# A change to a kernel

A Trainium2 kernel in Tile. Each change is traced through the code before it is run; then its result is given, and at the end why.

## The inputs

From the reference program:

~~~python
kernel_name = 'mk_xattn_seq_d2_seqx_r2_b4c051'
~~~

The reference program's inputs, by name, type and shape:

~~~text
x: float32 [4, 1024, 512]
ctx_1024: float32 [4, 64, 512]
L0_xattn_Wq_s: float32 [16, 512, 32]
L0_xattn_bq_s: float32 [16, 32]
L0_xattn_Wk_s: float32 [16, 512, 32]
L0_xattn_bk_s: float32 [16, 32]
L0_xattn_Wv_s: float32 [16, 512, 32]
L0_xattn_bv_s: float32 [16, 32]
L0_xattn_W1: float32 [512, 512]
L0_xattn_b1: float32 [512]
L0_xattn_g1: float32 [512]
L0_xattn_be1: float32 [512]
L0_xattn_Wq_c: float32 [16, 512, 32]
L0_xattn_bq_c: float32 [16, 32]
L0_xattn_Wk_c: float32 [16, 512, 32]
L0_xattn_bk_c: float32 [16, 32]
L0_xattn_Wv_c: float32 [16, 512, 32]
L0_xattn_bv_c: float32 [16, 32]
L0_xattn_W2: float32 [512, 512]
L0_xattn_b2: float32 [512]
L0_xattn_g2: float32 [512]
L0_xattn_be2: float32 [512]
L0_xattn_g3: float32 [512]
L0_xattn_be3: float32 [512]
L0_xattn_Wf1: float32 [512, 2048]
L0_xattn_bf1: float32 [2048]
L0_xattn_Wf2: float32 [2048, 512]
L0_xattn_bf2: float32 [512]
L1_xattn_Wt: float32 [512, 512]
L1_xattn_bt: float32 [512]
L1_xattn_Wv: float32 [512, 512]
L1_xattn_bv: float32 [512]
L1_xattn_Wg: float32 [512, 1024]
L1_xattn_bg: float32 [512]
L1_xattn_gamma: float32 [512]
L1_xattn_beta: float32 [512]
~~~

## The kernel

This version passes the check below. Parts that the changes do not touch are left out, as marked.

~~~python
import math
from contextlib import ExitStack
import concourse.bass as bass
import concourse.tile as tile
from concourse import mybir
from concourse._compat import with_exitstack
from concourse.masks import make_identity
F32 = mybir.dt.float32
FR = mybir.dt.float32r
AF = mybir.ActivationFunctionType
ALU = mybir.AluOpType
AX = mybir.AxisListType
PSUM = bass.MemoryType.PSUM
DRAM = bass.MemoryType.DRAM
P = 128
B, T, C, H = 4, 1024, 512, 16
# ... lines 17 to 19 left out
NC = C // P
NF = FF // P
TG = 512
NJ = TG // P
NG = T // TG
NT = T // P
# ... lines 26 to 31 left out
Z = {'eb0': ['st', 's', 'st'], 'eb1': ['s', 'st'], 'tn': 0, 'alf': 30, 'spf': 2, 'vo': 0, 'ring': 5, 'rq': 'scalar', 'pf': 30, 'gt': 0, 'ge': ['vector', 'scalar', 'gpsimd'], 'gw': 1, 'chain': [(0, 0), (0, 1)], 'wst': 1, 'p4f': 0.75, 'sp0': 1, 'a0': 1.5, 'dv1': [1, 3, 5, 7], 'sn': 0, 'stay2': 4, 'jm': 2, 'banks': ['tp', 'tp', 'mm', 'mm'], 'tail': 'g0 S g1 D t4 t5 g2 t6 t7 g3 g4 g5 g6 g7', 'za': [0, 0, 0, 0, 0, 0, 0, 1], 'ba': [0, 0, 0, 0, 0, 1, 1, 1], 'hp': 500, 'grp': 2, 'grp0': 0, 'lag': 1, 's': 4, 'f': 0, 'st': 3, 'av': 1, 'tpm': 's', 'den': 'st', 'main': 1.0, 'ahead0': 1.5, 'ahead1': 1.5, 'phi0': 10, 'phi1': 10, 'dv': [], 'mp': 2, 'ahead_l': 1.5, 'spread': 1, 'amg': 1, 'amt': 1, 'sa1': 1, 'w2l': 0, 'a2k': 16, 'a2': 5, 'a2s': 4, 'xp': 12, 'late': [0.38, 0.25, 0.12, 0.25], 'tpl': 6, 'fill': 1.0, 'so0': 10, 'so1': 20, 'so2': 0, 'den_at': 0, 'o3': [0, 3, 1, 2], 'o9': [0, 7, 1, 6, 2, 5, 4, 3], 'o5': [0, 5, 1, 4, 2, 3], 'o7': [0, 7, 2, 1, 3, 6, 4, 5], 'val': {(0, 1): (1, 0), (1, 1): (0, 1), (2, 0): (1, 1)}, 'lat': [0.2, 1.0, 0], 'pt': 7, 'per': 1, 'den_add': 'p', 'dve': 1}
# ... lines 33 to 36 left out
def raw(ap):
    return ap.bitcast(F32)
@with_exitstack
def decoder_then_fusion(ctx: ExitStack, tc: tile.TileContext, x, ctxT, cols, rows,
# ... lines 41 to 45 left out
    dram = ctx.enter_context(tc.tile_pool(name="dram", bufs=1, space=DRAM))
    def chunks(w):
        return w.rearrange("(c p) n -> p c n", p=P)
    def load_row(pool, name, eng=None):
        i = ROWS.index(name)
        t = pool.tile([P, C], F32, tag=f"row_{name}", name=f"row_{name}")
        (eng or nc.scalar).dma_start(t, rows[i : i + 1, :].to_broadcast([P, C]))
        return t
    def split(hi, lo, src, uid, lo_eng=None):
        latest["hi"] = nc.scalar.copy(hi, src).ins
        (lo_eng or nc.vector).tensor_tensor(lo, src, hi, ALU.subtract)
    def split_biased(hi, lo, src, bias):
        nc.scalar.activation(hi, src, AF.Identity, bias=bias)
        nc.vector.scalar_tensor_tensor(lo, src, bias, hi, ALU.add, ALU.subtract)
    def products(ps, a, b, n_terms, a_at, b_at, begun=False):
        last = n_terms - 1
        for c in range(n_terms):
            for k, (i, j) in enumerate(((0, 0), (0, 1), (1, 0))):
                nc.tensor.matmul(ps, a_at(a[i], c), b_at(b[j], c), start=not begun and c == 0 and k == 0,
                                 stop=c == last and k == 2)
    def product_steps(psum_of, a, b, a_at, b_at, width, end, bias=None):
        held = {}
# ... lines 68 to 71 left out
                    nc.tensor.matmul(held["ps"], *bias(), start=True, stop=False)
            for k, (i, j) in enumerate(((0, 0), (0, 1), (1, 0))):
                nc.tensor.matmul(held["ps"], a_at(a()[i], c), b_at(b()[j], c),
                                 start=not bias and c == 0 and k == 0, stop=c == NC - 1 and k == 2)
# ... lines 76 to 83 left out
        speed = [v for v, s in zip(speed or [1.0] * len(streams), streams) if s]
        sooner = [v for v, s in zip(sooner or [0] * len(streams), streams) if s]
        streams = [s for s in streams if s]
        left = [sum(t for t, _ in s) or 1 for s in streams]
        total, at = list(left), [0] * len(streams)
# ... lines 89 to 99 left out
    def behind(*engines):
        stack = ExitStack()
        for eng in engines:
            last = next(i for i in reversed(nc.cur_bb.bb.instructions) if i.engine == eng.engine)
            stack.enter_context(tc.issue_after(last))
        return stack
    ident = const.tile([P, P], F32, tag="ident", name="ident")
# ... lines 107 to 117 left out
    def col(name, c):
        at = COL_AT[name] + c
        return colv[:, at : at + 1]
# ... lines 121 to 126 left out
        rstd = small.tile([P, 1], F32, tag="rstd", name=f"rstd_{uid}")
        nc.gpsimd.tensor_scalar(rstd, mv[:, 1:2], 1.0, EPS, ALU.mult, ALU.add)
        latest["rstd"] = nc.gpsimd.tensor_tensor(rstd, rstd, neg_half, ALU.pow).ins
        return mv[:, 0:1], rstd
    def normalise(dst, src, uid):
        mean, rstd = moments(src, uid)
        nc.vector.tensor_scalar(dst, src, mean, rstd, ALU.subtract, ALU.mult)
    groups = [(b, n) for b in range(B) for n in range(NG)]
    def dram_tiles(name, keys, shape):
        return {k: dram.tile(shape, F32, tag=f"{name}_{'_'.join(map(str, k))}",
                             name=f"{name}_{'_'.join(map(str, k))}") for k in keys}
# ... lines 138 to 144 left out
    x2_dram = dram_tiles("x2", tiles_all, [P, C])
    x3_dram = dram_tiles("x3", tiles_all, [P, C])
    wm_dram = dram.tile([P, 2, NC, C], F32, tag="wm_d", name="wm_d")
    side_dram = dram.tile([3, B, C], F32, tag="side_d", name="side_d")
# ... lines 149 to 153 left out
        src = part.rearrange("p c (b s) -> p c b s", s=S)
# ... lines 155 to 158 left out
        src = t.rearrange("p (n r d) -> p n r d", r=2, d=DH)
# ... lines 160 to 171 left out
    def invert_steps(b, n, eng=nc.scalar):
        flat = "h (a t) -> (h a) t"
        held = {}
        def load():
            held["dens"] = small.tile([P, H * TG // P], F32, tag="dens", name=f"dens_x{b}_{n}", bufs=2)
            eng.dma_start(held["dens"], den_dram[b, n].rearrange(flat, t=H * TG // P))
# ... lines 178 to 187 left out
            def load():
                held["low"] = pool.tile([P, C], FR, tag="chunk", name=f"{name}_l_{c}", bufs=slots)
                nc.scalar.dma_start(raw(held["low"]), chunks(w)[:, c, :])
# ... lines 191 to 202 left out
        parts = [pool.tile([P, NC, C], FR, tag=f"{name}{k}", name=f"{name}{k}") for k in range(2)]
# ... lines 204 to 226 left out
        side = every(chunks(WvT), wgv, wt)
# ... lines 228 to 230 left out
        held = {}
# ... lines 232 to 235 left out
        def halve(pool, name, tag, c):
            if c == 0:
                held[name] = [pool.tile([P, NC, C], FR, tag=f"{tag}{k}", name=f"{name}{k}") for k in range(2)]
            hi, lo = held[name]
            stream.take(lambda src: split(hi[:, c], lo[:, c], src, f"{name}_{c}"))
# ... lines 241 to 247 left out
            out_row = rows_pool.tile([P, C], F32, tag="side", name=f"side_{uid}", bufs=2)
# ... lines 249 to 262 left out
            def step(c):
                if c == 0:
                    held["ps"] = psum(f"psp_{uid}")[:m]
                stream.take(lambda w: nc.tensor.matmul(held["ps"], held[a][:, c, :], w, start=c == 0, stop=c == NC - 1))
                if c == NC - 1:
                    put(held["ps"], m, bias, dst, uid)
# ... lines 269 to 322 left out
            def turn():
                ps = psum("pvt")
                for o in range(NC):
                    nc.tensor.transpose(ps[:, o * B : (o + 1) * B], held["row_v"][:B, o * P : (o + 1) * P],
                                        ident[:B, :B])
                vpT = rows_pool.tile([P, NC, B], F32, tag="vpT", name="vpT")
                nc.vector.tensor_copy(vpT.rearrange("p c b -> p (c b)"), ps[:, : NC * B])
                held["vpT"] = vpT
# ... lines 331 to 342 left out
    def self_attention(ph):
# ... lines 344 to 352 left out
        ptp = ph.enter_context(tc.tile_pool(name="pt_a", reuse_waits="tile", bufs=Z["pt"]))
        ps_s = ph.enter_context(tc.tile_pool(name="ps_s", reuse_waits="tile", bufs=Z["s"], space=PSUM))
        ps_st = ph.enter_context(tc.tile_pool(name="ps_st", reuse_waits="tile", bufs=Z["st"], space=PSUM)) if Z["st"] else None
        ps_av = ph.enter_context(tc.tile_pool(name="ps_av", reuse_waits="tile", bufs=Z["av"], space=PSUM))
        ps_f = ph.enter_context(tc.tile_pool(name="ps_f", reuse_waits="tile", bufs=Z["f"], space=PSUM)) if Z["f"] else None
        ps_of = {"s": (ps_s, "s"), "st": (ps_st, "st") if ps_st else (ps_s, "s"), "f": (ps_f, "f"), "av": (ps_av, "av")}
        ring = ph.enter_context(tc.tile_pool(name="ring_a", reuse_waits="tile", bufs=1))
# ... lines 360 to 362 left out
        wp = fronts_of.enter_context(tc.tile_pool(name="w_a", reuse_waits="tile", bufs=4))
        xp = fronts_of.enter_context(tc.tile_pool(name="xp_a", reuse_waits="tile", bufs=4))
        xnp = fronts_of.enter_context(tc.tile_pool(name="xn_a", reuse_waits="tile", bufs=1))
# ... lines 366 to 379 left out
        ones = cst.tile([P, DH], F32, tag="ones", name="ones")
# ... lines 381 to 390 left out
        xn = {}
# ... lines 392 to 394 left out
            def load(j):
                i = n * NJ + j
                t = xp.tile([P, C], F32, tag="x", name=f"x_{b}_{i}")
                nc.sync.dma_start(t, x[b, i * P : (i + 1) * P, :])
                normalise(t, t, f"{uid}_{j}")
                hs.append(t)
# ... lines 401 to 425 left out
        slices = {}
# ... lines 427 to 445 left out
            def load():
                if n == 0:
                    ws["v"] = weight_slice("v", half, C // 2)
            def end(ps, j):
                v = outp.tile([P, C // 2], F32, tag="vout", name=f"vout_{b}_{n}_{half}_{j}")
                nc.scalar.copy(v, ps)
                nc.sync.dma_start(v_dram[b,][:, n * NJ + j, half * (C // 2) : (half + 1) * (C // 2)], v)
# ... lines 453 to 463 left out
                def load(which=which):
                    if n == 0:
                        ws[which, g] = weight_slice(which, g, P)
# ... lines 467 to 517 left out
            def begin():
                held["top"] = small.tile([P, HG, NJ, NG], F32, tag="top", name=f"top_{u}", bufs=2)
                held["least"] = small.tile([P, HG, NJ], F32, tag="least", name=f"least_{u}", bufs=2)
# ... lines 521 to 567 left out
                st = ps_of["st"][0].tile([P, m, w], F32, tag=ps_of["st"][1], name=f"st_{u}_{kb}_{r}")
# ... lines 569 to 629 left out
                def end():
                    dens = outp.tile([P, TG], F32, tag="dens", name=f"dens_{u}", bufs=1)
                    nc.scalar.copy(dens, den)
                    for n in range(NG):
                        if shared := columns(tiles, n):
                            nc.sync.dma_start(den_dram[b, n][g * HG : (g + 1) * HG, shared[1]],
                                              dens[::DH, shared[0]])
# ... lines 637 to 653 left out
        pieces = []
# ... lines 655 to 679 left out
        pieces[AHEAD] = pieces[2] + pieces[3] + loads(2, 0) + pieces[AHEAD][:k]
        early_banks[:] = ["s"]
        current = []
        def switch(name):
            def step():
                while current:
                    current.pop().__exit__(None, None, None)
                if name:
                    current.append(tc.tile_pool(name=name, bufs=1, reuse_waits="tile"))
                    step.pool = current[-1].__enter__()
            step.tile = lambda *a, **kw: step.pool.tile(*a, **kw)
            return step
        def late_steps():
            rows_pool = ph.enter_context(tc.tile_pool(name="rows_a", bufs=1, reuse_waits="tile"))
# ... lines 694 to 696 left out
            for name, part, wait in [parts[i] for i in ((0, 2, 1) if Z["vo"] else (0, 1, 2))]:
# ... lines 698 to 700 left out
                if Z["spread"]:
                    part = [(wait * 10000 / lead, f) for _, f in part[:lead]] + part[lead:]
                else:
                    part.insert(lead, (wait * 10000, lambda: None))
# ... lines 705 to 710 left out
        def in_turn(step):
            with behind(nc.scalar, nc.vector):
                step()
# ... lines 714 to 716 left out
        for i, pair in enumerate(split_steps(ring, Z["ring"])):
            apart(2 * NC + i, *pair)
        pieces[Z["pf"]].append((0, prefetch))
        for i, step in enumerate(clear_steps(mask[:, : HG * S])):
# ... lines 721 to 723 left out
        begun = []
# ... lines 725 to 751 left out
        first, others, end = tail()
# ... lines 753 to 757 left out
    def cross_attention(ph):
        def pool(name, bufs=1, **kw):
            return ph.enter_context(tc.tile_pool(name=f"{name}_x", bufs=bufs, reuse_waits="tile", **kw))
        w1p, rowp, hp, wqp, xnp, wts = pool("w1"), pool("row"), pool("hp", 4), pool("wq"), pool("xn"), pool("wts")
        sap, avp, xp = pool("sa", side="right"), pool("av", 2, side="right"), pool("xp", Z["xp"], side="right")
        ps_mm = ph.enter_context(tc.tile_pool(name="ps_mm_x", reuse_waits="tile", bufs=3, space=PSUM))
        ps_tp = ph.enter_context(tc.tile_pool(name="ps_tp_x", reuse_waits="tile", bufs=1, space=PSUM))
        ps_av = ph.enter_context(tc.tile_pool(name="ps_av_x", reuse_waits="tile", bufs=2, space=PSUM))
        ps_sc = ph.enter_context(tc.tile_pool(name="ps_sc_x", reuse_waits="tile", bufs=2, space=PSUM))
        def psum(name):
            return ps_mm.tile([P, TG], F32, tag="mm", name=name)
# ... lines 769 to 778 left out
        ptp = ph.enter_context(tc.tile_pool(name="pt_x", reuse_waits="tile", bufs=3))
        big = ph.enter_context(tc.tile_pool(name="big_x", reuse_waits="tile", bufs=1))
        def parts_of(name, uid, bufs=1):
# ... lines 782 to 785 left out
        def self_parts(b, n):
            uid = f"x{b}_{n}"
            def begin():
                if b == B - 1:
                    for step in invert_steps(b, n, nc.sync):
                        step()
                sas[b, n] = parts_of("qT", uid, 2) if Z["sa1"] and (b, n) == groups[1] else parts_of("sa", uid)
            def divide(g):
                inv = avp.tile([P, TG], F32, tag="inv", name=f"inv_{uid}_{g}")
                src = inv_dram[b, n].rearrange("(g r) t -> g r t", r=HG)
# ... lines 796 to 804 left out
        def self_end(b, n):
            uid = f"x{b}_{n}"
            xs, hs, held = [], [], {}
            def load(j):
                i = n * NJ + j
                t = xp.tile([P, C], F32, tag="x", name=f"x_{uid}_{j}")
                nc.sync.dma_start(t, x[b, i * P : (i + 1) * P, :])
                if (b, n) not in BY_ROWS:
                    nc.gpsimd.tensor_tensor(t, t, b1, ALU.add)
                xs.append(t)
# ... lines 815 to 820 left out
            def turn(c):
# ... lines 822 to 824 left out
                xn = held["xn"]
                tp = psum(f"tpn_{uid}_{c}")
# ... lines 827 to 833 left out
            loads = [(0, lambda j=j: load(j)) for j in range(NJ)]
# ... lines 835 to 840 left out
            turns = [(TG, lambda c=c: turn(c)) for c in range(NC)]
# ... lines 842 to 848 left out
        def cross(b, n):
            xs, qT = state[b, n]
# ... lines 851 to 853 left out
            def scores(j, half):
# ... lines 855 to 865 left out
                if half:
                    nc.vector.tensor_scalar(top, top, QSCALE, None, ALU.mult)
                    for h in range(HH):
                        nc.scalar.activation(pr[:, h], sc[:, h], AF.Exp, scale=-QSCALE,
                                             bias=top[:, h : h + 1], accum_out=den[:, h : h + 1])
# ... lines 871 to 878 left out
            def turn(j, half):
                uid = f"c{b}_{n * NJ + j}_{half}"
                pr = held.pop((j, half)).rearrange("p h s -> p (h s)")
                tp = ps_tp.tile([P, TG], F32, tag="tp", name=f"tpp_{uid}")
# ... lines 883 to 907 left out
            def project(j):
                return product_steps(lambda: ps_av.tile([P, C], F32, tag="av", name=f"po_c{b}_{n * NJ + j}"),
# ... lines 910 to 927 left out
        ends = [self_end(*at) for at in groups] + [([], [], [], [])] * 3
# ... lines 929 to 935 left out
        def load_context(b):
            eng = nc.sync if b else nc.scalar
# ... lines 938 to 940 left out
        gate = ExitStack()
        k = Z["a2k"]
        run(ends[1][1][:k])
        if Z["a2"] == 5:
# ... lines 945 to 948 left out
            if Z["gt"] == 1:
                gate = behind(*(getattr(nc, e) for e in Z["ge"]))
# ... lines 951 to 953 left out
        if Z["gt"] == 2:
            gate = behind(*(getattr(nc, e) for e in Z["ge"]))
        w2 = []
# ... lines 957 to 967 left out
                run(ends[2][0])
            run(ends[1][2])
        for k, at in enumerate(groups):
            later = list(ends[k + 1][3]) + ends[k + 2][2]
            for i, step in enumerate(ends[k + 3][0]):
                later.insert(2 * i, step)
            steps = cross(*at)
# ... lines 975 to 1136 stand in the diff
            cp = coupling[b]
# ... lines 1138 to 1154 stand in the diff
            nc.vector.tensor_scalar(rw, rw, inv, None, ALU.mult)
            rows_at["rw"] = rw
            for k, name in enumerate(("vision", "vgate")):
# ... lines 1158 to 1183 stand in the diff
            rw = rows_at["rw"][:, i : i + 1]
            nc.vector.scalar_tensor_tensor(gate, rows_at["vgate"], rw, gate, ALU.mult, ALU.add)
            nc.scalar.activation(gate, gate, AF.Sigmoid)
            nc.vector.scalar_tensor_tensor(gate, gate, rw, rows_at["vision"], ALU.mult, ALU.mult)
            nc.vector.tensor_tensor(gate, gate, z, ALU.add)
            mean, rstd = moments(gate, f"o{b}_{i}")
            if by == "P":
                shift = small.tile([P, 1], F32, tag="shift", name=f"shift_o{b}_{i}", bufs=2)
                nc.gpsimd.tensor_scalar(shift, mean, rstd, -1.0, ALU.mult, ALU.mult)
                nc.scalar.activation(g, gate, AF.Identity, bias=shift, scale=rstd)
                nc.gpsimd.tensor_tensor(g, g, rows_at["gamma"], ALU.mult)
                nc.gpsimd.tensor_tensor(g, g, rows_at["beta"], ALU.add)
            else:
                nc.vector.scalar_tensor_tensor(g, gate, mean, rows_at["gamma"], ALU.subtract, ALU.mult)
                if by == "M":
                    nc.scalar.activation(g, g, AF.Copy, scale=rstd)
                    nc.gpsimd.tensor_tensor(g, g, rows_at["beta"], ALU.add)
# ... lines 1201 to 1224 stand in the diff
                if item in "SD":
                    behind.close()
                    behind.enter_context(tc.issue_after(spread if item == "S" else summed))
# ... lines 1228 to 1249 stand in the diff
                nc.sync.dma_start(raw(rows_at["wm"][k]), wm_dram[:, k])
            rows_at["gamma"], rows_at["beta"] = load_row(t2, "gamma"), load_row(t2, "beta")
            rows_at["a0"] = t2.tile([P, B], F32, tag="a0", name="a0")
# ... lines 1253 to 1289 stand in the diff
_OUT = (B, T, C)
def kernel(**inputs):
    import numpy as np
    import concourse.bacc as bacc
    from concourse.bass_utils import run_bass_kernel_spmd as run
    a = {k: np.asarray(v) for k, v in inputs.items()}
    l0 = {k[len("L0_xattn_"):]: v for k, v in a.items() if k.startswith("L0_xattn_")}
# ... lines 1297 to 1314 left out
    args = [nc.dram_tensor(k, v.shape, mybir.dt.from_np(v.dtype), kind="ExternalInput").ap()
            for k, v in arrays.items()]
    args.append(nc.dram_tensor("out_0", _OUT, F32, kind="ExternalOutput").ap())
# ... lines 1318 to 1321 left out
~~~

## The check

Each version is built for the chip and then run in the instruction-level simulator with its race detector on. The run must end, and the outputs must be finite and agree with the reference within bounds. A version can fail by a data race, a semaphore race, a deadlock, NaN or inf, wrong values, a read of memory that it has not written, or a refusal by the build. The simulator fills memory that was never written with NaN and refuses most reads of bytes that still belong to an earlier tile. Tile gives a tile its slot at its first write; tiles of one tag take their slots in the order in which the code first writes them, while other ready work may be reordered; a deadlock over slots is found when the kernel is built.

## Change 1, to the kernel above

~~~diff
--- before.py
+++ after.py
@@ -975,162 +975,253 @@
             if k == 0 and Z["w2l"]:
                 steps.insert(Z["w2l"], (0, load_w2))
             run(steps, ends[k + 2][1] + later, speed=(1.5,1.0))
+    PRODUCTS = ("X11", "T1", "T2", "X21", "T3", "X22", "T4")
+    NPR = len(PRODUCTS)
+    HC = NC // 2
+    NP = NF // 2
+    RC = 4
     coupling = [const.tile([P, NT], F32, tag=f"coupling_{b}", name=f"coupling_{b}") for b in range(B)]
     gate_dram = dram_tiles("gd", tiles_all, [P, C])
+    wp_dram = dram_tiles("wpd", [(p, i) for p in range(NP) for i in range(NPR)], [P, 2, HC, P])
+    w2f_dram = dram_tiles("w2fd", [(f,) for f in range(NF)], [P, 2, C])
     def feed_forward(ph):
         def pool(name, bufs=1, **kw):
             return ph.enter_context(tc.tile_pool(name=f"{name}_f", bufs=bufs, reuse_waits="tile", **kw))
-        xp, xnp, gz, t512 = pool("xp", 4), pool("xn"), pool("gz", 4), pool("t512", 2)
-        ps_mm = [pool(f"mm{k}", space=PSUM) for k in range(2)]
-        ps_tp = [pool(f"tp{k}", space=PSUM) for k in range(2)]
-        ps_acc = pool("acc", 4, space=PSUM)
-        turn_of = {"mm": 0, "tp": 0}
-        def bank(kind, name):
-            pools = {"mm": ps_mm, "tp": ps_tp}[kind]
-            turn_of[kind] += 1
-            return pools[turn_of[kind] % 2].tile([P, TG], F32, tag=kind, name=name)
-        def psum_tp(name):
-            return bank("tp", name)
-        rows_at = {}
-        STAY = {1: 12, 2: Z["stay2"]}
-        kept_pools = {(w, f): pool(f"wf{w}_{f}") for f in range(NF) for w in (1, 2) if f < STAY[w]}
-        wp = pool("w", 2)
-        kept, slices = {}, {}
-        def weight(which, f):
-            if (which, f) in kept:
-                return kept[which, f]
-            stay = f < STAY[which]
-            t = (kept_pools[which, f] if stay else wp).tile([P, 2, C], FR, tag=f"wf{which}", name=f"wf{which}_{f}")
-            if (which, f) in slices:
-                nc.sync.dma_start(raw(t), slices[which, f])
+        tok, wp, t3 = pool("tok", 10), pool("wp", 6), pool("t3", 6)
+        xin = {name: pool(f"in{name}") for name in ("X11", "T1")}
+        xin |= {name: pool(f"in{name}", side="right") for name in ("T2", "X21", "T3")}
+        xin |= {name: pool(f"in{name}") for name in ("X22", "T4")}
+        hsp, hfp, w2p, yp = pool("hs", 4), pool("hf", 6), pool("w2", RC), pool("y", NT + 1)
+        ps_acc = pool("acc", NJ, space=PSUM)
+        ps_mm = pool("mm", 4, space=PSUM)
+        def bank(name):
+            return ps_mm.tile([P, TG], F32, tag="mm", name=name)
+        def token_tile(name):
+            return tok.tile([P, C], F32, tag="t", name=name)
+        rows_at, ys = {}, {}
+        def operand(name, uid):
+            return xin[name].tile([P, 2, HC, TG], FR, tag=name, name=f"in{name}_{uid}")
+        stages, sums = {}, {}
+        def stage_tile(p, name):
+            return token_tile(name) if p else yp.tile([P, C], F32, tag="y", name=name)
+        def load_stages(p):
+            for f in (2 * p, 2 * p + 1):
+                st = stages[f] = stage_tile(p, f"st_wf1_{f}").rearrange("p (c h) -> p c h", c=NC)
+                nc.scalar.dma_start(st, chunks(Wf1)[:, :, f * P : (f + 1) * P])
+        def sum_stages(p):
+            one, two = stages[2 * p], stages[2 * p + 1]
+            low, high = slice(0, HC), slice(HC, NC)
+            a, b = [stage_tile(p, f"sw{k}_{p}").rearrange("p (k c h) -> p k c h", k=2, c=HC) for k in range(2)]
+            nc.vector.tensor_tensor(a[:, 0], two[:, low], two[:, high], ALU.add)
+            nc.vector.tensor_tensor(a[:, 1], a[:, 0], one[:, low], ALU.subtract)
+            nc.gpsimd.tensor_tensor(b[:, 0], one[:, low], two[:, low], ALU.subtract)
+            nc.vector.tensor_tensor(b[:, 1], one[:, high], a[:, 1], ALU.subtract)
+            sums[p] = {"X11": one[:, low], "T1": a[:, 0], "T2": a[:, 1], "X21": one[:, high],
+                       "T3": b[:, 0], "X22": b[:, 1], "T4": two[:, high]}
+        pieces = [(b, p, i) for b in range(B) for p in range(NP) for i in range(NPR)]
+        made = {}
+        def piece(k):
+            if k >= len(pieces):
+                return
+            b, p, i = pieces[k]
+            name = PRODUCTS[i]
+            t = made[k] = wp.tile([P, 2, HC, P], FR, tag="wp", name=f"wp_{b}_{p}_{i}")
+            if b:
+                nc.sync.dma_start(raw(t), wp_dram[p, i])
+                return
+            if i == 0:
+                sum_stages(p)
+                if p + 1 < NP:
+                    load_stages(p + 1)
+            src = sums[p][name]
+            if name == "T4":
+                nc.scalar.mul(t[:, 0], src, -1.0)
+                nc.vector.scalar_tensor_tensor(t[:, 1], src, -1.0, raw(t[:, 0]), ALU.mult, ALU.subtract)
+            else:
+                nc.scalar.copy(t[:, 0], src)
+                nc.vector.tensor_tensor(t[:, 1], src, raw(t[:, 0]), ALU.subtract)
+            nc.sync.dma_start(wp_dram[p, i], raw(t))
+        w2s = {}
+        def weight2(b, f):
+            if f >= NF:
+                b, f = b + 1, f - NF
+            if b == B:
+                return
+            t = w2s[b, f] = w2p.tile([P, 2, C], FR, tag="w2", name=f"wf2_{b}_{f}")
+            if b:
+                nc.sync.dma_start(raw(t), w2f_dram[f,])
+                return
+            st = token_tile(f"st_wf2_{f}")
+            nc.sync.dma_start(st, Wf2[f * P : (f + 1) * P, :])
+            split(t[:, 0], t[:, 1], st, f"wf2_{f}")
+            nc.sync.dma_start(w2f_dram[f,], raw(t))
+        def front(b):
+            xs, ops, held = {}, {}, {}
+            def load(i):
+                t = xs[i] = token_tile(f"h_f{b}_{i}")
+                nc.sync.dma_start(t, x2_dram[b, i])
+                normalise(t, t, f"f{b}_{i}")
+            def turned(n, c):
+                tp = bank(f"tpn_f{b}_{n}_{c}")
+                for j in range(NJ):
+                    nc.tensor.transpose(tp[:, j * P : (j + 1) * P],
+                                        xs[n * NJ + j][:, c * P : (c + 1) * P], ident)
+                return tp
+            def scaled(dst, tp, c):
+                nc.scalar.activation(dst, tp, AF.Identity, bias=col("be3", c), scale=col("g3", c))
+            def room(name, c):
+                return t3.tile([P, TG], F32, tag="t3", name=f"{name}_{b}_{c}")
+            def parts(name, c, src, low_by=None):
+                if c == 0:
+                    ops[name] = operand(name, b)
+                split(ops[name][:, 0, c], ops[name][:, 1, c], src, f"{name}_{b}_{c}", low_by)
+            def x12(c):
+                held["x12", c] = room("x12", c)
+                scaled(held["x12", c], turned(1, c), c)
+            def x11(c):
+                tp = turned(0, c)
+                scaled(tp, tp, c)
+                parts("X11", c, tp)
+                t1 = held["t1", c] = room("t1", c)
+                nc.vector.tensor_tensor(t1, held["x12", c], tp, ALU.subtract)
+                parts("T1", c, t1, nc.gpsimd)
+            def x22(c):
+                tp = turned(1, HC + c)
+                scaled(tp, tp, HC + c)
+                t2 = held["t2", c] = room("t2", c)
+                nc.vector.tensor_tensor(t2, tp, held["t1", c], ALU.subtract)
+                parts("T2", c, t2, nc.gpsimd)
+                t = held["x12", c]
+                nc.vector.tensor_tensor(t, tp, t, ALU.subtract)
+                parts("T3", c, t, nc.gpsimd)
+                parts("X22", c, tp)
+            def x21(c):
+                tp = turned(0, HC + c)
+                scaled(tp, tp, HC + c)
+                parts("X21", c, tp)
+                t4 = room("t4", c)
+                nc.vector.tensor_tensor(t4, held["t2", c], tp, ALU.subtract)
+                parts("T4", c, t4, nc.gpsimd)
+            return ([(C, lambda i=i: load(i)) for i in range(NT)],
+                    [(TG, lambda f=f, c=c: f(c)) for f in (x12, x11, x22, x21) for c in range(HC)], ops)
+        hidden = {}
+        def first(b, p, ops):
+            one, two = 2 * p, 2 * p + 1
+            tmp = {}
+            def room(name):
+                t = tmp[name] = t3.tile([P, TG], F32, tag="t3", name=f"{name}_{b}_{p}")
                 return t
-            st = gz.tile([P, C], F32, tag="g", name=f"st_wf{which}_{f}")
-            eng = nc.scalar if which == 1 else nc.sync
-            if which == 1:
-                eng.dma_start(st.rearrange("p (c h) -> p c h", c=NC),
-                              chunks(Wf1)[:, :, f * P : (f + 1) * P])
-            else:
-                eng.dma_start(st, Wf2[f * P : (f + 1) * P, :])
-            split(t[:, 0], t[:, 1], st, f"wf{which}_{f}")
-            if stay:
-                kept[which, f] = t
-            else:
-                slices[which, f] = dram.tile([P, 2, C], F32, tag=f"wf{which}d{f}", name=f"wf{which}d{f}")
-                nc.sync.dma_start(slices[which, f], raw(t))
-            return t
-        def input_parts(n, name):
-            pool, tag = ((xnp, "xn"), (t2, "late"))[n]
-            return [pool.tile([P, NC, TG], FR, tag=f"{tag}{k}", name=f"{name}{k}") for k in range(2)]
-        def front(b, n):
-            uid = f"f{b}_{n}"
-            hs, held = [], {}
-            def load(j):
-                t = xp.tile([P, C], F32, tag="x", name=f"h_{uid}_{j}")
-                nc.sync.dma_start(t, x2_dram[b, n * NJ + j])
-                normalise(t, t, f"{uid}_{j}")
-                hs.append(t)
-            def turn(c):
-                if c == 0:
-                    held["xn"] = input_parts(n, f"xn_{uid}_")
-                xn = held["xn"]
-                tp = psum_tp(f"tpn_{uid}_{c}")
-                for j, t in enumerate(hs):
-                    nc.tensor.transpose(tp[:, j * P : (j + 1) * P], t[:, c * P : (c + 1) * P], ident)
-                nc.scalar.activation(tp, tp, AF.Identity, bias=col("be3", c), scale=col("g3", c))
-                split(xn[0][:, c, :], xn[1][:, c, :], tp, f"{uid}_{c}")
-            return ([(C, lambda j=j: load(j)) for j in range(NJ)],
-                    [(TG, lambda c=c: turn(c)) for c in range(NC)], held)
-        ys, early = {}, []
-        def at_end(b):
-            return b == B - 1
-        def kept_tiles(b):
-            return range(NT - NJ, NT) if at_end(b) else ()
-        def feed(b, n, xn):
-            uid = f"f{b}_{n}"
-            held, w, acc, done = {}, {}, [], []
-            def begin():
-                if n == 0:
-                    rows_at["agree"] = t512.tile([P, C], F32, tag="agree", name=f"agree_{b}", bufs=1)
-                    nc.sync.dma_start(rows_at["agree"], side_dram[2, b : b + 1, :].to_broadcast([P, C]))
-                for j in range(NJ):
-                    y = xp.tile([P, C], F32, tag="y", name=f"y_{uid}_{j}", bufs=5)
-                    nc.sync.dma_start(y, x2_dram[b, n * NJ + j])
-                    nc.gpsimd.tensor_tensor(y, y, bf2, ALU.add)
-                    ys[b, n * NJ + j] = y
-            def hidden(ps, f):
-                nc.scalar.activation(ps, ps, AF.Relu, bias=col("bf1", f))
-                parts = [t512.tile([P, TG], FR, tag=f"hs{i}", name=f"hs{i}_{uid}_{f}") for i in range(2)]
-                split(parts[0], parts[1], ps, f"h_{uid}_{f}")
-                held[f] = parts
-            def first(f):
-                def load():
-                    w[1, f] = weight(1, f).rearrange("p k (c h) -> p k c h", c=NC)
-                    w[2, f] = weight(2, f)
-                return [(0, load)] + product_steps(
-                    lambda: bank("mm", f"ph_{uid}_{f}"),
-                    lambda: [w[1, f][:, 0], w[1, f][:, 1]], lambda: xn["xn"],
-                    lambda w, c: w[:, c, :], lambda t, c: t[:, c, :], TG, lambda ps: hidden(ps, f))
-            def second(f):
-                def step(j):
-                    if f == 0:
-                        acc.append(ps_acc.tile([P, C], F32, tag="acc", name=f"acc_{uid}_{j}"))
-                    last = f == NF - 1
-                    with tc.issue_after(done[-1]) if done else ExitStack():
-                        for m, (i0, i1) in enumerate(((0, 0), (0, 1), (1, 0))):
-                            mm = nc.tensor.matmul(acc[j], held[f][i0][:, j * P : (j + 1) * P], w[2, f][:, i1],
-                                                  start=f == 0 and m == 0, stop=last and m == 2)
-                    if last:
-                        if Z["jm"] and (b, n) == groups[-1]:
-                            done.append(mm.ins)
-                        end(j)
-                return [(3 * C, lambda j=j: step(j)) for j in range(NJ)]
-            def end(j):
-                i = n * NJ + j
-                y = ys[b, i]
-                nc.vector.tensor_tensor(y, acc[j], y, ALU.add)
-                if i not in kept_tiles(b):
+            def copied(name, ps):
+                nc.scalar.copy(room(name), ps)
+            def plus(dst, src, add, f=None, eng=nc.vector):
+                if f is None:
+                    eng.tensor_tensor(dst, src, tmp[add], ALU.add)
+                else:
+                    eng.scalar_tensor_tensor(dst, src, col("bf1", f), tmp[add], ALU.add, ALU.add)
+            def to_parts(ps, f):
+                t = hidden[b, 0, f] = hsp.tile([P, 2, TG], FR, tag="hs", name=f"hs_{b}_0_{f}")
+                relu_parts(t, ps)
+            def whole(f):
+                t = hidden[b, 1, f] = hfp.tile([P, TG], F32, tag="hf", name=f"hf_{b}_{f}")
+                return t
+            def after_p6(ps):
+                plus(room("p16"), ps, "p1")
+                plus(room("p156"), tmp["p16"], "p5", eng=nc.gpsimd)
+            def after_p2(ps):
+                plus(ps, ps, "p1", one)
+                to_parts(ps, one)
+            def after_p7(ps):
+                plus(room("p167"), ps, "p16", two)
+                plus(whole(two), tmp["p167"], "p5", eng=nc.gpsimd)
+            def after_p3(ps):
+                plus(whole(one), ps, "p156", one)
+            def after_p4(ps):
+                plus(ps, ps, "p167")
+                to_parts(ps, two)
+            after = [lambda ps: copied("p1", ps), lambda ps: copied("p5", ps),
+                     after_p6, after_p2, after_p7, after_p3, after_p4]
+            def step(i):
+                ps = bank(f"ph_{b}_{p}_{i}")
+                n = (b * NP + p) * NPR + i
+                w, x = made.pop(n), ops[PRODUCTS[i]]
+                for c in range(HC):
+                    for m, (q, r) in enumerate(((0, 0), (0, 1), (1, 0))):
+                        nc.tensor.matmul(ps, w[:, q, c], x[:, r, c], start=c == 0 and m == 0,
+                                         stop=c == HC - 1 and m == 2)
+                after[i](ps)
+                piece(n + 6)
+            return [(6 * TG, lambda i=i: step(i)) for i in range(NPR)]
+        def relu_parts(t, src):
+            nc.scalar.activation(t[:, 0], src, AF.Relu)
+            nc.vector.scalar_tensor_tensor(t[:, 1], src, 0.0, raw(t[:, 0]), ALU.max, ALU.subtract)
+        accs, done = {}, []
+        def second(b, n, f, apart=False):
+            begins, ends = f % RC == 0, f % RC == RC - 1
+            def step(j):
+                if begins:
+                    accs[j] = ps_acc.tile([P, C], F32, tag="acc", name=f"acc_{b}_{n}_{f}_{j}")
+                with tc.issue_after(done[-1]) if done else ExitStack():
+                    for m, (q, r) in enumerate(((0, 0), (0, 1), (1, 0))):
+                        mm = nc.tensor.matmul(accs[j], hidden[b, n, f][:, q, j * P : (j + 1) * P], w2s[b, f][:, r],
+                                              start=begins and m == 0, stop=ends and m == 2)
+                if ends:
+                    if apart:
+                        done.append(mm.ins)
+                    drain(b, n * NJ + j, accs[j], f == NF - 1)
+                if j == NJ - 1 and n == NG - 1:
+                    weight2(b, f + RC)
+            return [(3 * C, lambda j=j: step(j)) for j in range(NJ)]
+        def drain(b, i, acc, last):
+            y = ys[b, i]
+            nc.vector.tensor_tensor(y, acc, y, ALU.add)
+            if last:
+                if b < B - 1:
                     nc.sync.dma_start(x3_dram[b, i], y)
-                junk = t512.tile([P, C], F32, tag="junk", name=f"junk_{uid}_{j}")
-                nc.vector.tensor_tensor_reduce(junk, y, rows_at["agree"], 1.0, 0.0, ALU.mult, ALU.add,
+                nc.vector.tensor_tensor_reduce(acc, y, rows_at["agree"], 1.0, 0.0, ALU.mult, ALU.add,
                                                coupling[b][:, i : i + 1])
-            def others(turns, ahead):
-                steps = [(0, begin)]
-                together = NF - (Z["jm"] if (b, n) == groups[-1] else 0)
-                turn_at = dict(zip(range(NF - NC - 1, NF - 1), turns))
-                def in_turn(step):
-                    with behind(nc.tensor):
-                        step()
-                for f in range(1, NF + 1):
-                    steps += first(f) if f < NF else ahead
-                    if f in turn_at:
-                        t, turn = turn_at[f]
-                        steps.append((t, lambda turn=turn: in_turn(turn)))
-                    if f <= together:
-                        steps += second(f - 1)
-                late = [second(f) for f in range(together, NF)]
-                return steps + [step for j in range(NJ) for step in [l[j] for l in late]]
-            return first(0), others
+        def halve(b, f):
+            def step():
+                t = hsp.tile([P, 2, TG], FR, tag="hs", name=f"hs_{b}_1_{f}")
+                relu_parts(t, hidden[b, 1, f])
+                hidden[b, 1, f] = t
+            return (0, step)
+        def sums_first(b, p):
+            return second(b, 0, 2 * p) + second(b, 0, 2 * p + 1)
+        def sums_second(b, r, part):
+            f = r * RC + 2 * part
+            if part == 0:
+                return ([halve(b, f), halve(b, f + 1)] + second(b, 1, f) + [halve(b, f + 2)]
+                        + second(b, 1, f + 1) + [halve(b, f + 3)])
+            if b == B - 1 and r == NF // RC - 1:
+                pair = second(b, 1, f), second(b, 1, f + 1, apart=True)
+                return [s[j] for j in range(NJ) for s in pair]
+            return second(b, 1, f) + second(b, 1, f + 1)
+        def residual(b, i):
+            y = ys[b, i] = yp.tile([P, C], F32, tag="y", name=f"y_{b}_{i}")
+            nc.sync.dma_start(y, x2_dram[b, i])
+            nc.gpsimd.tensor_tensor(y, y, bf2, ALU.add)
+        def load_agree(b):
+            rows_at["agree"] = t2.tile([P, C], F32, tag="agree", name=f"agree_{b}")
+            nc.sync.dma_start(rows_at["agree"], side_dram[2, b : b + 1, :].to_broadcast([P, C]))
         def turned(b, i, xT):
-            uid = f"o{b}_{i}"
-            tp = bank("mm" if i in kept_tiles(b) else "tp", f"tp_{uid}")
+            tp = bank(f"tp_o{b}_{i}")
             for c in range(NC):
                 nc.tensor.transpose(tp[:, c * P : (c + 1) * P], ys[b, i][:, c * P : (c + 1) * P], ident)
-            split(*xT, tp.rearrange("p (c q) -> p c q", c=NC), uid)
-        def gates(b, n):
+            split(*xT, tp.rearrange("p (c q) -> p c q", c=NC), f"o{b}_{i}")
+        def gates(b, tiles):
             steps = []
-            for j in range(NJ):
-                i, held = n * NJ + j, {}
+            for i in tiles:
+                held = {}
                 uid = f"o{b}_{i}"
                 def turn(i=i, held=held, uid=uid):
-                    held["xT"] = [t2.tile([P, NC, P], FR, tag=f"xT{k}", name=f"xT{k}_{uid}", bufs=2)
-                                  for k in range(2)]
+                    held["xT"] = [t2.tile([P, NC, P], FR, tag=f"xT{k}", name=f"xT{k}_{uid}") for k in range(2)]
                     turned(b, i, held["xT"])
                 def end(ps, i=i, uid=uid):
-                    gp = t2.tile([P, C], F32, tag="gp", name=f"gp_{uid}")
+                    gp = token_tile(f"gp_{uid}")
                     nc.vector.tensor_tensor(gp, ps, rows_at["gb"], ALU.add)
                     nc.sync.dma_start(gate_dram[b, i], gp)
                 steps += [(2 * C, turn)] + product_steps(
-                    lambda uid=uid: psum_tp(f"pg_{uid}"), lambda held=held: held["xT"],
+                    lambda uid=uid: bank(f"pg_{uid}"), lambda held=held: held["xT"],
                     lambda: rows_at["wm"], lambda t, c: t[:, c, :], lambda w, c: w[:, c, :], C, end)
             return steps
         def routing(b):
@@ -1138,17 +1229,17 @@
             nc.vector.tensor_scalar(cp, cp, rows_at["a0"][:, b : b + 1], 2.0, ALU.add, ALU.mult)
             top = small.tile([P, 1], F32, tag="topr", name=f"topr_{b}", bufs=2)
             nc.vector.tensor_reduce(top, cp, AX.X, ALU.max)
-            ps = psum_tp(f"psr_{b}")
+            ps = bank(f"psr_{b}")
             nc.tensor.transpose(ps[:1, :P], top, ident)
             top1 = small.tile([1, 1], F32, tag="topr1", name=f"topr1_{b}", bufs=2)
             nc.vector.tensor_reduce(top1, ps[:1, :P], AX.X, ALU.max, negate=True)
-            ps = psum_tp(f"psb_{b}")
+            ps = bank(f"psb_{b}")
             spread = nc.tensor.matmul(ps[:, :1], rows_at["ones"][:1, :], top1, start=True, stop=True)
             nc.vector.tensor_copy(top, ps[:, :1])
             rw = small.tile([P, NT], F32, tag="rw", name=f"rw_{b}", bufs=2)
             den = small.tile([P, 1], F32, tag="denr", name=f"denr_{b}", bufs=2)
             nc.scalar.activation(rw, cp, AF.Exp, bias=top, accum_out=den)
-            ps = psum_tp(f"psd_{b}")
+            ps = bank(f"psd_{b}")
             summed = nc.tensor.matmul(ps[:, :1], rows_at["ones"], den, start=True, stop=True)
             inv = small.tile([P, 1], F32, tag="invr", name=f"invr_{b}", bufs=2)
             nc.vector.reciprocal(inv, ps[:, :1])
@@ -1158,26 +1249,20 @@
                 rows_at[name] = t2.tile([P, C], F32, tag=name, name=f"{name}_{b}")
                 nc.sync.dma_start(rows_at[name], side_dram[k, b : b + 1, :].to_broadcast([P, C]))
             return spread.ins, summed.ins
-        def fetch(b, i):
-            g, z = [gz.tile([P, C], F32, tag=tag, name=f"{tag}_o{b}_{i}") for tag in "gz"]
+        def fuse(b, i):
+            uid = f"o{b}_{i}"
+            g, z = token_tile(f"g_{uid}"), token_tile(f"z_{uid}")
             nc.sync.dma_start(g, gate_dram[b, i])
             nc.sync.dma_start(z, x3_dram[b, i])
-            return g, g, z
-        def fuse(b, i, gate, g, z, z_eng=None, at_once=False, sooner=0):
-            uid = f"o{b}_{i}"
             rw = rows_at["rw"][:, i : i + 1]
-            with tc.high_priority(offset=sooner) if sooner else ExitStack():
-                nc.vector.scalar_tensor_tensor(g, rows_at["vgate"], rw, gate, ALU.mult, ALU.add)
-                nc.scalar.activation(g, g, AF.Sigmoid)
-                nc.vector.scalar_tensor_tensor(g, rows_at["vision"], rw, g, ALU.mult, ALU.mult)
-                (z_eng or nc.gpsimd).tensor_tensor(g, g, z, ALU.add)
-                mean, rstd = moments(g, uid)
+            nc.vector.scalar_tensor_tensor(g, rows_at["vgate"], rw, g, ALU.mult, ALU.add)
+            nc.scalar.activation(g, g, AF.Sigmoid)
+            nc.vector.scalar_tensor_tensor(g, rows_at["vision"], rw, g, ALU.mult, ALU.mult)
+            nc.gpsimd.tensor_tensor(g, g, z, ALU.add)
+            mean, rstd = moments(g, uid)
             nc.vector.scalar_tensor_tensor(g, g, mean, rows_at["gamma"], ALU.subtract, ALU.mult)
-            if at_once:
-                nc.vector.scalar_tensor_tensor(g, g, rstd, rows_at["beta"], ALU.mult, ALU.add)
-            else:
-                nc.scalar.activation(g, g, AF.Copy, scale=rstd)
-                nc.gpsimd.tensor_tensor(g, g, rows_at["beta"], ALU.add)
+            nc.scalar.activation(g, g, AF.Copy, scale=rstd)
+            nc.gpsimd.tensor_tensor(g, g, rows_at["beta"], ALU.add)
             nc.sync.dma_start(out[b, i * P : (i + 1) * P, :], g)
         AT_END = "PPPPMMVV"
         def fuse_in_place(b, i, gate, g, z, by):
@@ -1201,24 +1286,25 @@
                 else:
                     nc.vector.scalar_tensor_tensor(g, g, rstd, rows_at["beta"], ALU.mult, ALU.add)
             nc.sync.dma_start(out[b, i * P : (i + 1) * P, :], g)
+        end_rooms = {}
+        def end_room(k):
+            names = PRODUCTS[:4]
+            end_rooms[k] = [operand(name, f"end{k}").rearrange("p a c t -> p (a c) t")
+                            for name in names[2 * k : 2 * k + 2]]
+        def end_parts(i):
+            at = slice(i % NJ * P, (i % NJ + 1) * P)
+            return [t[:, :, at] for t in end_rooms[i // NJ]]
         def finish():
             b = B - 1
-            zs = []
-            for i in range(NT - NJ):
-                z = gz.tile([P, C], F32, tag="z", name=f"z_o{b}_{i}")
-                nc.sync.dma_start(z, x3_dram[b, i])
-                zs.append(z)
-            zs += [ys[b, i] for i in range(NT - NJ, NT)]
             spread, summed = routing(b)
-            late = input_parts(1, "xTl")
-            at = [slice(j * P, (j + 1) * P) for j in range(NJ)]
-            xTs = [[t[:, :, s] for t in early] for s in at] + [[t[:, :, s] for t in late] for s in at]
+            end_room(1)
             gs = {}
             def gate(i):
-                kind = ["acc"] * NJ + Z["banks"]
-                ps = ps_acc.tile([P, C], F32, tag="acc", name=f"pg_o{b}_{i}") if i < NJ else bank(kind[i], f"pg_o{b}_{i}")
+                ps = (ps_acc.tile([P, C], F32, tag="acc", name=f"pg_o{b}_{i}") if i < NJ
+                      else bank(f"pg_o{b}_{i}"))
                 nc.tensor.matmul(ps, rows_at["ones_r"], rows_at["gb_r"], start=True, stop=False)
-                products(ps, xTs[i], rows_at["wm"], NC, lambda t, c: t[:, c, :], lambda w, c: w[:, c, :], begun=True)
+                products(ps, end_parts(i), rows_at["wm"], NC, lambda t, c: t[:, c, :], lambda w, c: w[:, c, :],
+                         begun=True)
                 gs[i] = ps
             behind = ExitStack()
             for item in Z["tail"].split():
@@ -1228,22 +1314,12 @@
                 elif item[0] == "g":
                     gate(int(item[1]))
                 else:
-                    i = int(item[1])
-                    turned(b, i, xTs[i])
+                    turned(b, int(item[1]), end_parts(int(item[1])))
             behind.close()
             for i in range(NT):
-                g = (gz if i % 2 else xp).tile([P, C], F32, tag="g" if i % 2 else "x", name=f"g_o{b}_{i}")
+                g = token_tile(f"g_o{b}_{i}")
                 with tc.high_priority(offset=30) if i == NT - 1 else ExitStack():
-                    fuse_in_place(b, i, gs[i], g, zs[i], AT_END[i])
-        t2 = pool("t2")
-        bf2 = load_row(t2, "bf2")
-        loads, turns, xn = front(*groups[0])
-        run(loads + turns)
-        begun, others = feed(*groups[0], xn)
-        loads, turns, xn = front(*groups[1])
-        ahead, others_next = feed(*groups[1], xn)
-        run(begun + others(turns, ahead), loads, speed=(1.0, 2.0))
-        others = others_next
+                    fuse_in_place(b, i, gs[i], g, ys[b, i], AT_END[i])
         def constants():
             rows_at["wm"] = [t2.tile([P, NC, C], FR, tag=f"wm{k}", name=f"wm{k}") for k in range(2)]
             for k in range(2):
@@ -1253,37 +1329,60 @@
             nc.sync.dma_start(rows_at["a0"], agree0_dram.to_broadcast([P, B]))
             rows_at["gb"] = t2.tile([P, C], F32, tag="gb", name="gb")
             nc.sync.dma_start(rows_at["gb"], gate_bias_dram.to_broadcast([P, C]))
+            rows_at["ones"] = t2.tile([P, P], F32, tag="ones", name="ones_g")
+            nc.gpsimd.memset(rows_at["ones"], 1.0)
+        def bias_rows():
             rows_at["ones_r"] = t2.tile([2, P], FR, tag="ones_r", name="ones_r")
             nc.gpsimd.memset(raw(rows_at["ones_r"]), 1.0)
-            gb = rows_at["gb_r"] = t2.tile([2, C], FR, tag="gbr", name="gbr")
-            low = t2.tile([1, C], FR, tag="gbl", name="gbl")
+            gb = rows_at["gb_r"] = xin["T3"].tile([P, 2, HC, TG], FR, tag="T3", name="gbr")
+            gb = rows_at["gb_r"] = gb[:2, 0, 0, :]
+            low = xin["X22"].tile([P, 2, HC, TG], FR, tag="X22", name="gbl")[:1, 0, 0, :]
             nc.vector.tensor_copy(gb[:1], rows_at["gb"][:1])
-            nc.vector.tensor_tensor(low, rows_at["gb"][:1], gb[:1], ALU.subtract)
+            nc.vector.tensor_tensor(low, rows_at["gb"][:1], raw(gb[:1]), ALU.subtract)
             nc.sync.dma_start(raw(gb[1:]), raw(low))
-            rows_at["ones"] = t2.tile([P, P], F32, tag="ones", name="ones_g")
-            nc.gpsimd.memset(rows_at["ones"], 1.0)
-        constants()
-        fused = []
-        for k in range(1, len(groups) + 1):
-            b, n = groups[k - 1]
-            side = gates(b, n)
-            if k == len(groups) - 1:
-                side = [(0, lambda: early.extend(input_parts(0, "xTe")))]
-                side += [(2 * C, lambda i=i: turned(b, i, [t[:, :, i * P : (i + 1) * P] for t in early]))
-                         for i in range(NJ)]
-            if n == NG - 1 and k < len(groups):
-                side.append((C, lambda b=b: routing(b)))
-                fused = [(2 * C, lambda b=b, i=i: fuse(b, i, *fetch(b, i))) for i in range(NT)]
-            if k == len(groups):
+        load_stages(0)
+        loads, turns, ops = front(0)
+        run(loads[:NJ])
+        for k in range(6):
+            piece(k)
+        run(loads[NJ:])
+        run(turns)
+        t2 = pool("t2")
+        bf2 = load_row(t2, "bf2")
+        for f in range(RC):
+            weight2(0, f)
+        held = []
+        for b in range(B):
+            g = lambda *tiles: gates(b - 1, tiles) if b else []
+            fu = lambda *tiles: [(2 * C, lambda b=b, i=i: fuse(b - 1, i)) for i in tiles] if b else []
+            ry = lambda n: [(C, lambda b=b, i=i: residual(b, i)) for i in range(n * NJ, (n + 1) * NJ)]
+            ro = [(C, lambda b=b: routing(b - 1))] if b else []
+            if b:
+                run(first(b, 0, ops), held, g(0, 1, 2, 3))
+            else:
+                run(first(b, 0, ops))
+                constants()
+            run(first(b, 1, ops), sums_first(b, 0), ry(0) + g(4, 5))
+            run(first(b, 2, ops), sums_first(b, 1) + sums_second(b, 0, 0) + sums_second(b, 0, 1),
+                g(6, 7) + ry(1) + ro + fu(0))
+            run(first(b, 3, ops), sums_first(b, 2), fu(1))
+            run(first(b, 4, ops), sums_first(b, 3) + sums_second(b, 1, 0) + sums_second(b, 1, 1), fu(2, 3, 4))
+            run(first(b, 5, ops), sums_first(b, 4), fu(5))
+            loads, turns, next_ops = front(b + 1) if b + 1 < B else ([], [], None)
+            run(first(b, 6, ops), sums_first(b, 5) + sums_second(b, 2, 0) + sums_second(b, 2, 1),
+                fu(6, 7) + [(0, lambda b=b: load_agree(b))] + loads[:2])
+            run(first(b, 7, ops), sums_first(b, 6), loads[2:] + turns[:4])
+            if b + 1 < B:
+                run(sums_first(b, 7) + sums_second(b, 3, 0), turns[4:])
+                held = sums_second(b, 3, 1)
+                ops = next_ops
+            else:
+                bias_rows()
+                end_room(0)
+                run(sums_first(b, 7))
+                run(sums_second(b, 3, 0) + sums_second(b, 3, 1),
+                    [(2 * C, lambda i=i: turned(b, i, end_parts(i))) for i in range(NJ)])
                 finish()
-                break
-            held_over, now, fused = ([], fused[:3], fused[3:]) if n == NG - 1 else (fused, [], [])
-            loads, turns, ahead, others_next = [], [], [], None
-            if k + 1 < len(groups):
-                loads, turns, xn = front(*groups[k + 1])
-                ahead, others_next = feed(*groups[k + 1], xn)
-            run(others(turns, ahead), held_over + loads + side + now, speed=(1.0, 1.3))
-            others = others_next
     for phase in (self_attention, cross_attention, feed_forward):
         with ExitStack() as ph:
             phase(ph)
~~~

### Trace

1. Diff, in order.
 - Constants PRODUCTS, HC=2, NP=8, RC=4, and the DRAM tiles `wp_dram` and `w2f_dram`.
 - Pools replaced: `tok` 10, `wp` 6, `t3` 6, seven `in*`, `hs` 4, `hf` 6, `w2` 4, `y` 9; PSUM `acc` 4 and `mm` 4.
 - `load_stages`, `sum_stages`, `piece`, `weight2`: weight operands, spilled to DRAM at b=0 and reread later.
 - `front`: seven input operands for one batch.
 - `first`: seven products per pair of hidden slices.
 - `second`, `drain`, `halve`: second matmul, four slices per PSUM group.
 - `gates`, `routing`, `fuse`: tags become `tok` and `mm`.
 - `end_room`, `finish`, `bias_rows`: the tail reuses `in*` slots.
 - Driver loop over b.

2. Algebra. With A11=one low, A12=one high, A21=two low, A22=two high: `a[:, 0]`=A21+A22, `a[:, 1]`=that−A11, `b[:, 0]`=A11−A21, `b[:, 1]`=A12−`a[:, 1]`. Inputs: t1=x12−x11, t2=x22−t1, T3=x22−x12, t4=t2−x21. These are the Winograd sums. The pairs are X11·A11, T1·S1, T2·S2, X21·A12, T3·S3, X22·S4, T4·(−A22).
 Outputs: `after_p2` gives P1+P2 for (one, n0). `after_p3` gives P3+p156 for (one, n1). `after_p7` gives p167+P5 for (two, n1). `after_p4` gives p167−P4, the minus being in `nc.scalar.mul(t[:, 0], src, -1.0)`. All four are right.

3. Is bf1 added once everywhere? `after_p2` and `after_p3` pass `one`. `after_p7` puts `two` into p167, which both "two" outputs share, and `after_p4` passes no f. Once each. `relu_parts` then forms max(src,0) minus its rounded half, which is the correct low part.

4. Engines. GpSimd must not touch PSUM. Its calls read, among others, `one`/`two`, `p16`, `p5`, `p167`, t1, t2, the x12 room and t4, all SBUF; `whole(two)` is SBUF. X11, X21 and X22 come from PSUM and use the default vector engine. VectorE may take one PSUM tensor input, as the Trainium skill's PSUM page states: `t1` takes SBUF x12 and PSUM tp, and `plus(ps, ps, "p1", one)` takes PSUM plus SBUF. Legal.

5. PSUM: `acc` 4 plus `mm` 4, each [128,512] fp32, is 8 banks of 8. Each open accumulation group has its own bank, so one group's start cannot clear another's bits.

6. SBUF in KiB per partition: tok 20, wp 12, t3 12, in 7×8=56, hs 16, hf 12, w2 16, y 18, total 162. t2: bf2, agree, gamma, beta, gb, vision and vgate 14, wm 16, xT 4, ones and ones_r 1, about 35. New sum about 197.
 Replaced: x and y 18, xn 16, gz 16, t512 14, kept slices 64, w 16, t2 about 59 (late 16, wm 16, xT 8, the rest 19), about 203. The phase shrinks, so space closes.

7. `tok` at the start. `loads[:NJ]` takes 4. `piece(0)` calls `load_stages(1)`, taking 2 (p=0 stages and sums sit in `y`). `loads[NJ:]` takes 4. That is exactly 10. `weight2(0,0)` needs an 11th, but `run(turns)` precedes it and frees the eight h tiles. Middle trip: stages p 2, sums p 2, stages p+1 2, one st_wf2, total 7.
 End of b=0: eight h tiles with p=7's four exceed 10, but piece 55, the last reader of those four, is issued at step 0 of p=7 and needs only the wp slot of piece 49, freed by that same step's matmuls. No cycle.

8. `wp`: step n pops piece n, then `piece(n + 6)` takes its slot. The key `(b * NP + p) * NPR + i` equals the index in `pieces`. The b>0 reads of `wp_dram[p, i]` follow the b=0 writes.

9. `t3`, 6 slots. `first` holds p1, p5, p16, p156 and p167; in p=7 the four turns of `front` hold x12 twice and t1 twice. Could p167 be stuck behind the front's rooms in p=7? The front stream is 6 loads and 4 turns of equal weight. x12(0) begins near 0.6 and x11(0) near 0.8, while p167 is made at step 4 of 7, near 0.57. The selection lines of `run` are left out; with proportional progress p167 comes first. Even with two x12 tiles before it, p1 was released at step 3. In the remaining turns, t4 waits for t1 and x12, both last read in x22. Closes under that reading.

10. `hs`, 4 slots. During p=2: halve f0 and f1 after `sums_first(b,1)`, then f2 only after second f0 and f3 after second f1, so at most two halves live, plus at most two from `first(b,2)`. At a batch change `held` keeps f14 and f15, and `first(b,0)` takes two. Four each time. `hf`: two per p, four consumed per pair of trips, peak at most 6 of 6.

11. `w2`, 4 slots: `weight2(b, f + RC)` runs after j=3 of second(b,1,f), the last reader of that slot. sums_first(b,2) wants f=4,5, loaded in the p=2 run. f=12 to 15 roll over to b+1, f 0 to 3; f 2 and 3 are loaded during `held`, before sums_first(b+1,1). b=3 returns at `if b == B`.

12. `ys` before `drain`. n=0 drains at f=3 in the p=2 run, with `ry(0)` in p=1. n=1 drains in that same p=2 run, at second-stream step 20 of 24, 0.833 onward. For b≥1 `ry(1)` stands behind `g(6, 7)`. If a gate weighs 2C+12C, the third stream is 28C+4C+C+2C=35C, and residuals 4 to 7 begin at 0.80, 0.83, 0.86 and 0.89, against drains at 0.83, 0.875, 0.917 and 0.958. Each residual leads. The weights inside `product_steps` are unprinted, so this is narrow; a heavier gate weight would narrow it further.

13. `y` slots: eight of b−1 plus one spare. `ry(0)` in p=1 follows gates 0 to 3, run in the trip before, so four are free. `ry(1)` follows gates 4 to 7. Closes.

14. Operand reuse. X11(b+1) waits on X11(b), whose last reader is step 0 of p=7; x11 is traced later, near 0.8. T2, T3, X22, X21 and T4 are written by `turns[4:]`, after `first(b,7)` has ended.

15. Tail. `bias_rows` and `end_room(0)` run after the last `first`, so T3, X22, X11 and T1 are free; `end_room(1)` takes T2 and X21. The view "p (a c) t" is [128,4,512], sliced by 128 columns per tile, which fits [P,NC,P]. gb_r row 0 is copied, row 1 comes by DMA from `low`; both are written before `gate`. `mm`: routing uses three transient banks, t4 to t7 four transient ones, then g4 to g7 hold four. g0 to g3 hold `acc` after the last drains release it. Eight g tiles fit in `tok`, and z is `ys[b, i]`, still live. t5 to t7 each read a drained y.

16. `agree` is reloaded in p=6, after the `held` drains of b−1 and before f=15. Routing(b−1) in p=2 follows all coupling columns. `fuse` reads `gate_dram` and `x3_dram` written earlier, since `drain` stores for b<3.

17. Precision: every product keeps three hi/lo terms, and the Winograd sums are fp32. Added cancellation is a few roundings, small beside fp32 checks of usual width; the bounds are not printed.

18. Weighing. No fault followed from a printed line. The riskiest new access is `ys[b, i]` in `drain` for n=1 during p=2, closed by `ry(1)` leading at 0.80 against 0.833. The next is the `t3` sharing of step 9. The forecast is a pass, with residual doubt on those two interleavings and on slot cycles.

Verdict before the run: it passes the check (chance of passing: 76 in 100).

### Result

The version passed the check.

## Why change 1 passed

A near version deadlocked:

~~~text
DeadlockException: Deadlock detected!
Tile wp_0_0_6_16439 (needed by I-16440, InstActivation from kernel.py::1036) is waiting for a slot of tag 'wp' of pool 'wp_f' (bufs=6); all of that tag's slots are held by wp_0_0_0_16228, wp_0_0_1_16242, wp_0_0_2_16246, wp_0_0_3_16250, wp_0_0_4_16254, wp_0_0_5_16258.
Tile h_f0_7_16292 (needed by I-16293, InstDMACopy from kernel.py::1060) is waiting for a slot of tag 't' of pool 'tok_f' (bufs=10); all of that tag's slots are held by h_f0_0_16188, h_f0_1_16198, h_f0_2_16208, h_f0_3_16218, h_f0_4_16262, h_f0_5_16272, h_f0_6_16282, st_wf1_1_16186, st_wf1_2_16235, st_wf1_3_16237.
[cut]
~~~

From that version to this one (the hunks that bear on the fault; one other is left out):

~~~diff
--- before.py
+++ after.py
@@ -1003,12 +1003,14 @@
             return xin[name].tile([P, 2, HC, TG], FR, tag=name, name=f"in{name}_{uid}")
         stages, sums = {}, {}
+        def stage_tile(p, name):
+            return token_tile(name) if p else yp.tile([P, C], F32, tag="y", name=name)
         def load_stages(p):
             for f in (2 * p, 2 * p + 1):
-                st = stages[f] = token_tile(f"st_wf1_{f}").rearrange("p (c h) -> p c h", c=NC)
+                st = stages[f] = stage_tile(p, f"st_wf1_{f}").rearrange("p (c h) -> p c h", c=NC)
                 nc.scalar.dma_start(st, chunks(Wf1)[:, :, f * P : (f + 1) * P])
         def sum_stages(p):
             one, two = stages[2 * p], stages[2 * p + 1]
             low, high = slice(0, HC), slice(HC, NC)
-            a, b = [token_tile(f"sw{k}_{p}").rearrange("p (k c h) -> p k c h", k=2, c=HC) for k in range(2)]
+            a, b = [stage_tile(p, f"sw{k}_{p}").rearrange("p (k c h) -> p k c h", k=2, c=HC) for k in range(2)]
             nc.vector.tensor_tensor(a[:, 0], two[:, low], two[:, high], ALU.add)
             nc.vector.tensor_tensor(a[:, 1], a[:, 0], one[:, low], ALU.subtract)
~~~

The tightest place is the start of the phase, before the first product.

Near version: `load_stages(0)` put st_wf1_0 and st_wf1_1 into `tok`, beside eight `h` tiles, two sum tiles and st_wf1_2 and st_wf1_3. That is 14 requests for 10 slots.

The message lists seven `h` tiles and st_wf1_1, st_wf1_2, st_wf1_3 as holders. st_wf1_0 and both sum tiles are not among the holders: they were already free, since the first six pieces are their last readers. Only T4 still reads st_wf1_1: `"T4": two[:, high]`. T4 is piece 6, wp_0_0_6, and all six `wp` slots are full. The first slot frees after step 0's matmuls. These need an `mm` bank, and the tiles of that tag are first written in code order on four banks: the eight banks of `front` come first, and those of `x12` need h_f0_7, which waits for a `tok` slot. The cycle is closed.

This version: `return token_tile(name) if p else yp.tile(` moves the four p=0 tiles to `y`, which has nine slots and no residual until `ry(0)` in the p=1 run. `tok` then holds eight `h` tiles and st_wf1_2, st_wf1_3: exactly 10. `weight2` asks for an eleventh only after `run(turns)`.

The deciding rule comes from the message: a tile waits while all slots of its tag are held, and such a cycle stops the build.

On a chip. No chip run of this version is shown, and a pass in the simulator leaves that open.

The trace in hindsight. The forecast was right. Step 7 decided it: "That is exactly 10", with p=0 stages and sums in `y`. It closes the real risk by count, though it does not spell out the T4 and `wp` half of the cycle, and the last step ranks `ys` first instead.



Step 9 rested on left-out lines of `run`, step 12 on guessed gate weights, step 17 on unprinted bounds. The pass settles these for this build and the check's inputs: `ys` keys existed before `drain`, no slot cycle arose over `t3`, and the sums met the bounds. It does not confirm the guessed fractions themselves.

To carry over. When preloaded weights share a tag with activation tiles, count every tile alive before the first matmul, and find the last reader of each staged tile: here the seventh piece, which cannot be made until one of six `wp` slots is freed.
